# A change to a kernel

A Trainium2 kernel in Tile. Each change is traced through the code before it is run; then its result is given, and at the end why.

## The inputs

The reference program's inputs, by name, type and shape:

~~~text
x: float32 [32, 128, 128]
ctx_1024: float32 [32, 77, 128]
mask_1x1xSxS2_ik0: int32 [1, 1, 128, 77]
L0_xattn_W_q: float32 [128, 128]
L0_xattn_b_q: float32 [128]
L0_xattn_W_k: float32 [128, 128]
L0_xattn_b_k: float32 [128]
L0_xattn_W_v: float32 [128, 128]
L0_xattn_b_v: float32 [128]
L0_xattn_W_o: float32 [128, 128]
L0_xattn_b_o: float32 [128]
L0_ffn_Wp: float32 [128, 128]
L0_ffn_sim_matrix: float32 [8, 128]
L0_ffn_temperature: float32 []
L0_ffn_W1: float32 [8, 128, 512]
L0_ffn_b1: float32 [8, 512]
L0_ffn_W2: float32 [8, 512, 128]
L0_ffn_b2: float32 [8, 128]
~~~

## The kernel

This version passes the check below. Parts that the changes do not touch are left out, as marked.

~~~python
import math
from contextlib import ExitStack
import concourse.bass as bass
import concourse.tile as tile
from concourse import mybir
from concourse.masks import make_identity
from concourse._compat import with_exitstack
F32 = mybir.dt.float32
I32 = mybir.dt.int32
U32 = mybir.dt.uint32
BF16 = mybir.dt.bfloat16
AF = mybir.ActivationFunctionType
ALU = mybir.AluOpType
AX = mybir.AxisListType
PSUM = bass.MemoryType.PSUM
P = 128
NB = 32
S = 128
SK = 77
D = 128
H = 16
DK = D // H
G = 4
J = H // G
E = 8
F = 512
FC = F // P
BB = 4
NBLK = NB // BB
TB = BB * S
W = 256
WH = W // P
LIST = NB * S
NT = (2 * NB * S + E * (W - 1)) // W
EARLY = 5
NT1 = -(-(2 * EARLY * TB - E * (W - 1)) // W)
NT2 = NT - NT1
ROW = D + 1
NPART = 3 * H
SCALE = 1.0 / math.sqrt(DK)
WCOLS = F + FC * D + FC + D
AHEAD = 3
ZR = 8
FAR = 1 << 20
EPS_LN = 1e-5
EPS_L2SQ = 1e-24
NEG = -3e38
@with_exitstack
def kernel_body(
    ctx: ExitStack,
    tc: tile.TileContext,
    x: bass.AP,
# ... lines 53 to 70 left out
):
    nc = tc.nc
    cpool = ctx.enter_context(tc.tile_pool(name="const", bufs=1))
    keep = ctx.enter_context(tc.tile_pool(name="keep", bufs=1))
    ctx.enter_context(tc.manual_schedule())
    def const_load(shape, src, name, eng):
        t = cpool.tile(shape, F32, name=name)
        eng.dma_start(out=t, in_=src)
        return t
    wkT = const_load([D, D], wkT_d, "wkT", nc.scalar)
    wqT = const_load([D, D], wqT_d, "wqT", nc.scalar)
    bk = const_load([D, 1], bk_d, "bk", nc.scalar)
    mask_sb = cpool.tile([S, SK], I32, name="mask_sb")
# ... lines 84 to 86 left out
    def load_block():
        i = len(x2)
        x2.append(keep.tile([S, BB, D], F32, name=f"x2_{i}"))
        nc.sync.dma_start(
            out=x2[i], in_=x[i * BB : (i + 1) * BB].rearrange("b s d -> s b d")
        )
        ctxT.append(cpool.tile([D, BB * SK], F32, name=f"ctxT{i}"))
        nc.sync.dma_start(out=ctxT[i], in_=ctxT_d[:, i * BB * SK : (i + 1) * BB * SK])
# ... lines 95 to 97 left out
    idle = cpool.tile([P, 512], BF16, name="idle")
    nc.vector.memset(idle, 0.0)
    ident = cpool.tile([P, P], F32, name="ident")
    make_identity(nc, ident)
    neghalf = cpool.tile([P, NB], F32, name="neghalf")
    nc.gpsimd.memset(neghalf, -0.5)
    ones_bf = cpool.tile([P, P], BF16, name="ones_bf")
    nc.gpsimd.memset(ones_bf, 1.0)
    before = cpool.tile([P, P], BF16, name="before")
    nc.gpsimd.affine_select(
        before, ones_bf, pattern=[[1, P]], compare_op=ALU.is_gt, fill=0.0,
        base=0, channel_multiplier=-1,
    )
    sel = cpool.tile([P, H, SK], BF16, name="sel")
# ... lines 112 to 116 left out
    seen = cpool.tile([S, SK], F32, name="seen")
    nc.vector.memset(seen, NEG)
    zeros = cpool.tile([S, SK], F32, name="zeros")
    nc.vector.memset(zeros, 0.0)
    ones_k = cpool.tile([SK, SK], F32, name="ones_k")
    nc.vector.memset(ones_k, 1.0)
    wo = cpool.tile([P, 2, D], F32, name="wo")
    nc.gpsimd.memset(wo, 0.0)
    warm = cpool.tile([P, 1], F32, name="warm")
    nc.scalar.activation(warm, wo[:, 0, 0:1], AF.Sqrt)
    eps_ln = cpool.tile([P, 1], F32, name="eps_ln")
    nc.vector.memset(eps_ln, EPS_LN)
    ident_bf = cpool.tile([P, P], BF16, name="ident_bf")
    nc.vector.tensor_copy(ident_bf, ident)
    headmask = cpool.tile([P, J], F32, name="headmask")
# ... lines 132 to 137 left out
    lower = cpool.tile([P, 1], F32, name="lower")
# ... lines 139 to 144 left out
    upper = cpool.tile([P, 1], F32, name="upper")
    nc.vector.tensor_scalar(upper, lower, -1.0, 1.0, op0=ALU.mult, op1=ALU.add)
    hsel = cpool.tile([NPART, H], F32, name="hsel")
# ... lines 148 to 150 left out
    bqs = cpool.tile([D, 1], F32, name="bqs")
    def iota(shape, pattern, name, base=0, channel=0):
        t = cpool.tile(shape, F32, name=name)
        nc.gpsimd.iota(
            t, pattern=pattern, base=base, channel_multiplier=channel,
            allow_small_or_imprecise_dtypes=True,
        )
        return t
    vblks = []
    def clear_values():
        v = cpool.tile([SK, BB, H, 4 * DK], F32, name=f"vblk{len(vblks)}")
        nc.gpsimd.memset(v, 0.0)
        fields = v.rearrange("k b (a c h) e -> k b a c h e", a=2, h=2)
        for a in range(2):
            for h in range(2):
                at0 = 2 * DK * h + DK * (1 - a)
                nc.gpsimd.memset(fields[:, :, a, :, h, at0 : at0 + DK], 1.0)
        vblks.append(v)
    top = keep.tile([P, NB, 2], F32, name="top")
    nsq = keep.tile([P, NB], F32, name="nsq")
    run = keep.tile([P, E], F32, name="run")
    lists = nc.dram_tensor("lists", (E * LIST, ROW), F32, kind="Internal").ap()
    wall = nc.dram_tensor("wall", (E, P, WCOLS), F32, kind="Internal").ap()
    both = nc.dram_tensor("both", (2 * NB * S, D), F32, kind="Internal").ap()
    def unordered(ins, group):
        tc.declare_no_dep(ins.ins, group=group, reason="rows differ")
        tc.add_to_no_dep_group(group, ins.ins)
    def beyond(ins):
        tc.declare_no_dep(ins.ins, group="first tiles", reason="slots behind theirs")
        tc.add_to_no_dep_group("later slots", ins.ins)
    def behind(ins, product):
        if product is not None:
            tc.add_manual_dep(
                ins.ins, product.ins.name,
                mybir.DependencyInfo(
                    mybir.DependencyClass.Sync, mybir.DependencyReason.SCHED_ONLY
                ),
                reason="in step with TensorE",
            )
    def inverse_root(pool, out, v, tag):
        n = v.shape[-1]
        nc.gpsimd.tensor_tensor(out, v, neghalf[:, :n], ALU.pow)
        t = pool.tile([P, n], F32, tag=tag, name=tag)
        nc.gpsimd.tensor_tensor(t, out, out, ALU.mult)
        nc.gpsimd.tensor_tensor(t, t, v, ALU.mult)
        nc.gpsimd.tensor_scalar(t, t, -0.5, 1.5, op0=ALU.mult, op1=ALU.add)
        nc.gpsimd.tensor_tensor(out, out, t, ALU.mult)
    att = ExitStack()
    a1 = ctx.enter_context(tc.tile_pool(name="att1", bufs=1))
    p2 = ctx.enter_context(tc.tile_pool(name="att2", bufs=2))
    p3 = ctx.enter_context(tc.tile_pool(name="att3", bufs=3))
    psum = att.enter_context(tc.tile_pool(name="psum", bufs=1, space=PSUM))
    psA01 = psum.tile([P, 2, 512], F32, name="psA01")
    psA2 = psum.tile([P, 512], F32, name="psA2")
    psA3 = psum.tile([P, 512], F32, name="psA3")
    psB01 = psum.tile([P, 2, 512], F32, name="psB01")
    psB2 = psum.tile([P, 512], F32, name="psB2")
    psB3 = psum.tile([P, 512], F32, name="psB3")
    psA = [psA01[:, 0, :], psA01[:, 1, :], psA2, psA3]
    psB = [psB01[:, 0, :], psB01[:, 1, :], psB2, psB3]
    zrow = cpool.tile([P, ZR * ROW], F32, name="zrow")
    def clear(n):
        nc.sync.dma_start(
            out=lists[n * P * ZR : (n + 1) * P * ZR, :].rearrange("(p n) c -> p (n c)", n=ZR),
            in_=zrow,
        )
    made = {}
    def load_output():
        made["woT"] = const_load([D, D], woT_d, "woT", nc.sync)
        with nc.allow_non_contiguous_dma(reason="one column"):
            made["bv"] = const_load([D, 1], bv_d.rearrange("a d -> d a"), "bv", nc.sync)
        made["bo"] = const_load([P, D], bo_d.to_broadcast([P, D]), "bo", nc.sync)
        for n in range(H):
            a, m = divmod(n, H // 2)
            nc.sync.dma_start(
                out=wo[2 * DK * m + DK * a : 2 * DK * m + DK * (a + 1), a, :],
                in_=woT_d[n * DK : (n + 1) * DK, :],
            )
    def load_gate():
        made["wpT"] = const_load([D, D], wpT_d, "wpT", nc.sync)
        made["sim"] = const_load([E, D], sim_d, "sim", nc.sync)
        made["temp"] = const_load([P, 1], temp_d.to_broadcast([P, 1]), "temp", nc.sync)
        made["b2T"] = const_load([D, E], b2T_d, "b2T", nc.sync)
    def output_bias(bank):
        bvs = a1.tile([D, P], F32, name="bvs")
        nc.vector.tensor_copy(bvs, made["bv"].to_broadcast([D, P]))
        nc.tensor.matmul(bank[:, :D], bvs, made["woT"], start=True, stop=True)
        made["bias"] = a1.tile([P, D], F32, name="bias")
        nc.vector.tensor_tensor(made["bias"], bank[:, :D], made["bo"], ALU.add)
    def add_bias(i):
        nc.gpsimd.tensor_tensor(
            x2[i], x2[i], made["bias"].unsqueeze(1).to_broadcast([P, BB, D]), ALU.add
        )
    def expert_bias(bank):
        nc.tensor.transpose(bank[:E, :D], made["b2T"], ident)
        made["b2"] = a1.tile([E, D], F32, name="b2")
        nc.vector.tensor_copy(made["b2"], bank[:E, :D])
    def lay_out(e):
        if e < E:
# ... lines 250 to 253 left out
            )
            return
        with nc.allow_non_contiguous_dma(reason="a few bytes a partition, once"):
            nc.sync.dma_start(
                out=wall[:, :, F + FC * D : F + FC * D + FC].rearrange("e p c -> p e c"),
# ... lines 259 to 264 left out
    def similarity_norms():
        sq = a1.tile([E, D], F32, name="simsq")
        nc.vector.tensor_tensor(sq, made["sim"], made["sim"], ALU.mult)
        sn = a1.tile([P, 1], F32, name="simnorm")
        nc.vector.memset(sn, 1.0)
        nc.vector.tensor_reduce(sn[:E], sq, AX.X, ALU.add)
        nc.vector.tensor_scalar(sn[:E], sn[:E], EPS_L2SQ, None, op0=ALU.max)
        rn = a1.tile([P, 1], F32, name="simroot")
        inverse_root(a1, rn, sn, "simroot_t")
        made["rn"] = rn
    def similarities():
        made["simn"] = a1.tile([E, D], F32, name="simn")
        rtemp = a1.tile([P, 1], F32, name="rtemp")
        nc.vector.reciprocal(rtemp, made["temp"])
        nc.vector.tensor_scalar(
            made["simn"], made["sim"], made["rn"][:E], rtemp[:E], op0=ALU.mult, op1=ALU.mult
        )
    def turn_gate(bank):
        nc.tensor.transpose(bank[:, :E], made["simn"], ident[:E, :E])
        nc.tensor.transpose(bank[:, E : E + D], made["wpT"], ident)
        made["simT"] = a1.tile([D, E], F32, name="simT")
        nc.vector.tensor_copy(made["simT"], bank[:, :E])
        made["wp"] = a1.tile([D, D], F32, name="wp")
        nc.vector.tensor_copy(made["wp"], bank[:, E : E + D])
    def join_gate(bank):
        wps = made["wps"] = a1.tile([D, D + E], F32, name="wps")
        nc.vector.tensor_copy(wps[:, :D], made["wpT"])
        nc.tensor.matmul(bank[:, :E], made["wp"], made["simT"], start=True, stop=True)
        nc.vector.tensor_copy(wps[:, D:], bank[:, :E])
    mvs, inv, shift = {}, {}, {}
    def mv_of(k):
        if k not in mvs:
            mvs[k] = p2.tile([S, 2, BB, 2], F32, tag="mv", name="mv")
        return mvs[k]
    def stats(mv, src):
        st = p3.tile([S, nc.vector.BN_STATS_DIM], F32, tag="st", name="st")
        nc.vector.bn_stats(st, src)
        nc.vector.bn_aggr(mv, st)
    def stats1(i, b):
        stats(mv_of(i - 3)[:, 1, b, :], x2[i][:, b, :])
    def roots(k):
        lo, hi = (0 if k >= 0 else BB), (2 * BB if k + 3 < NBLK else BB)
        mv = mvs[k].rearrange("s a b c -> s (a b) c")
        ve = p2.tile([P, 2 * BB], F32, tag="ve", name="ve")
        rs = p2.tile([P, 2 * BB], F32, tag="rs", name="rs")
        sh = p2.tile([P, 2 * BB], F32, tag="sh", name="sh")
        cols = slice(lo, hi)
        nc.gpsimd.tensor_scalar(ve[:, cols], mv[:, cols, 1], EPS_LN, None, op0=ALU.add)
        inverse_root(p2, rs[:, cols], ve[:, cols], "rs_t")
        nc.gpsimd.tensor_tensor(sh[:, cols], mv[:, cols, 0], rs[:, cols], ALU.mult)
        nc.gpsimd.tensor_scalar(sh[:, cols], sh[:, cols], -1.0, None, op0=ALU.mult)
        inv[k], shift[k] = rs, sh
    def normed(dst, i, b, k, second):
        c = b + (0 if second else BB)
        nc.scalar.activation(
            dst, x2[i][:, b, :], AF.Identity,
            bias=shift[k][:, c : c + 1], scale=inv[k][:, c : c + 1],
        )
    xns, xnTs, qs, ks, kblks = {}, {}, {}, {}, {}
    def norm1(i):
        xns[i] = p2.tile([S, BB, D], F32, tag="xn", name="xn")
        for b in range(BB):
            normed(xns[i][:, b, :], i, b, i - 3, False)
    def turn1(i, bank):
        for b in range(BB):
            nc.tensor.transpose(bank[:, b * S : (b + 1) * S], xns[i][:, b, :], ident)
        xnTs[i] = p2.tile([D, TB], F32, tag="xnT", name="xnT")
        nc.scalar.copy(xnTs[i], bank)
    def project_q(i, bank):
        nc.tensor.matmul(bank, wqT, xnTs[i], start=True, stop=True)
        qs[i] = p2.tile([D, TB], F32, tag="q", name="q")
        nc.scalar.activation(qs[i], bank, AF.Identity, bias=bqs, scale=SCALE)
    def project_k(i, bank):
        nc.tensor.matmul(bank[:, : BB * SK], wkT, ctxT[i], start=True, stop=True)
        ks[i] = p2.tile([D, BB, SK], F32, tag="k", name="k")
        nc.scalar.activation(
            ks[i].rearrange("d b k -> d (b k)"), bank[:, : BB * SK], AF.Identity, bias=bk
        )
    def spread_k(i):
        kblks[i] = p2.tile([D, BB, J, SK], F32, tag="kblk", name="kblk")
        for j in range(J):
            nc.scalar.activation(
                kblks[i][:, :, j, :], ks[i], AF.Copy, scale=headmask[:, j : j + 1]
            )
    def project_v(i, bank):
        for b in range(BB):
            nc.tensor.matmul(
                bank[:SK, b * D : (b + 1) * D], ctxT[i][:, b * SK : (b + 1) * SK], wvT,
                start=True, stop=True,
            )
        src = bank[:SK].rearrange("k (b a c h d) -> k b a c h d", b=BB, a=2, h=2, d=DK)
        dst = vblks[i % 2].rearrange("k b (a c h) e -> k b a c h e", a=2, h=2)
        for a in range(2):
            for h in range(2):
# ... lines 359 to 361 left out
                )
    mxs, parts, pTs, cTs, sums, quotients, scores, turned = ({} for _ in range(8))
    def maxima(t):
        i, b = divmod(t, BB)
        for g in range(G):
            nc.tensor.matmul(
                psA[g][:, : J * SK], ident_bf, maskq.rearrange("s j k -> s (j k)"),
                start=True, stop=False,
            )
        for g in range(G):
            rows = slice(32 * g, 32 * g + 32)
            scores[t] = nc.tensor.matmul(
                psA[g][:, : J * SK],
                qs[i][rows, b * S : (b + 1) * S],
                kblks[i][rows, b].rearrange("d j k -> d (j k)"),
                start=False, stop=True,
            )
        mxs[t] = p3.tile([S, H], F32, tag="mx", name="mx")
# ... lines 380 to 390 left out
    def split(t):
        p = p3.tile([S, 3, H], BF16, tag="parts", name="parts")
        r = p3.tile([S, H], F32, tag="rest", name="rest_m")
        nc.gpsimd.tensor_copy(p[:, 0, :], mxs[t])
        nc.gpsimd.tensor_tensor(r, mxs[t], p[:, 0, :], ALU.subtract)
        nc.gpsimd.tensor_copy(p[:, 1, :], r)
        nc.gpsimd.tensor_tensor(p[:, 2, :], r, p[:, 1, :], ALU.subtract)
        parts[t] = p
    def turn_parts(t):
        turned[t] = nc.tensor.matmul(
            psA[3][:NPART, :S], parts[t].rearrange("s n h -> s (n h)"), ident_bf,
            start=True, stop=True,
        )
        nc.scalar.copy(adds[t % 3][:NPART], psA[3][:NPART, :S])
    def exponentials(t):
        i, b = divmod(t, BB)
        for j in range(J):
            for g in range(G):
                rows = slice(32 * g, 32 * g + 32)
                nc.tensor.matmul(
                    psB[g][:SK, j * S : (j + 1) * S],
                    kblks[i][rows, b, j, :],
                    qs[i][rows, b * S : (b + 1) * S],
                    start=(j == 0), stop=False,
                )
        for g in range(G):
            for j in range(J):
                nc.tensor.matmul(
                    psB[g][:SK, j * S : (j + 1) * S], sel[: NPART + SK, g * J + j, :],
                    adds[t % 3], start=False, stop=(j == J - 1),
                )
        pTs[t] = p2.tile([SK, H, S], F32, tag="pT", name="pT")
        nc.scalar.activation(
            pTs[t][:, : 2 * J, :].rearrange("k (g j) s -> k g (j s)", g=2),
            psB01[:SK], AF.Exp,
        )
        for g in (2, 3):
            nc.scalar.activation(
                pTs[t][:, g * J : (g + 1) * J, :].rearrange("k j s -> k (j s)"),
                psB[g][:SK], AF.Exp,
            )
    def context(t):
        i, b = divmod(t, BB)
        pc = psB[0][:, : 2 * S].rearrange("p (a s) -> p a s", a=2)
        for a in range(2):
            for h in range(2):
                for c in range(4):
                    n = a * (H // 2) + 2 * c + h
                    sums[t] = nc.tensor.matmul(
                        pc[32 * c : 32 * c + 32, a, :], vblks[i % 2][:, b, n, :],
                        pTs[t][:, n, :], start=(h == 0), stop=(h == 1),
                    )
        cs = p2.tile([P, 2, S], F32, tag="cs", name="cs")
        nc.scalar.copy(cs, pc)
        dn = p2.tile([P, S], F32, tag="dn", name="dn")
        nc.scalar.activation(dn, pc[:, 0, :], AF.Copy, scale=upper)
        nc.vector.scalar_tensor_tensor(
            dn, cs[:, 1, :], lower, dn, op0=ALU.mult, op1=ALU.add
        )
        nc.vector.reciprocal(dn, dn)
        quotients[t] = cs, dn
    def divide(t):
        cs, dn = quotients[t]
        rd = p2.tile([P, S], F32, tag="rd", name="rd")
        nc.vector.stream_shuffle(rd, dn, [p ^ DK for p in range(32)])
        cTs[t] = p2.tile([P, 2, S], F32, tag="cT", name="cT")
        nc.vector.tensor_tensor(
            cTs[t], cs, rd.unsqueeze(1).to_broadcast([P, 2, S]), ALU.mult
        )
    def output(t):
        i, b = divmod(t, BB)
        po = psA[1][:, :D]
        for a in range(2):
            nc.tensor.matmul(
                po, cTs[t][:, a, :], wo[:, a, :], start=(a == 0), stop=(a == 1)
            )
        nc.vector.tensor_tensor(x2[i][:, b, :], po, x2[i][:, b, :], ALU.add)
        stats(mv_of(i)[:, 0, b, :], x2[i][:, b, :])
    rows, xn2Ts, gates, hots, picks, places, slots = ({} for _ in range(7))
    def norm2(k):
        rows[k] = p2.tile([P, 2, BB, ROW], F32, tag="rows", name="rows")
        nc.gpsimd.iota(
            rows[k][:, :, :, D : D + 1].bitcast(I32),
            pattern=[[1, 2], [2 * S, BB], [0, 1]],
            base=2 * S * BB * k, channel_multiplier=2,
        )
        for b in range(BB):
            normed(rows[k][:, 0, b, :D], k, b, k, True)
        nc.scalar.copy(rows[k][:, 1, :, :D], rows[k][:, 0, :, :D])
    def turn2(k, bank):
        for b in range(BB):
            nc.tensor.transpose(bank[:, b * S : (b + 1) * S], rows[k][:, 0, b, :D], ident)
        xn2Ts[k] = p2.tile([D, TB], F32, tag="xn2T", name="xn2T")
        nc.scalar.copy(xn2Ts[k], bank)
    def project_gate(k, h, bank):
        if h == 0:
            gates[k] = p2.tile([P, BB, E], F32, tag="gate", name="gate")
        pp = bank[:, : 2 * (D + E)].rearrange("s (b e) -> s b e", b=2)
        for b in range(2):
            c = 2 * h + b
            nc.tensor.matmul(
                pp[:, b, :], xn2Ts[k][:, c * S : (c + 1) * S], made["wps"], start=True, stop=True
            )
        for b in range(2):
            junk = p2.tile([S, D], F32, tag="junk", name="junk")
# ... lines 496 to 501 left out
    def choose(k, h):
        gate = gates[k]
        if h == 0:
            bests[k] = p2.tile([P, BB, E], F32, tag="best", name="best")
            ats[k] = p2.tile([P, BB, E], U32, tag="at", name="at")
        for b in (2 * h, 2 * h + 1):
            nc.vector.max(bests[k][:, b, :], gate[:, b, :])
            nc.vector.max_index(ats[k][:, b, :], bests[k][:, b, :], gate[:, b, :])
    def mark(k):
        nc.vector.tensor_copy(top[:, k * BB : (k + 1) * BB, :], bests[k][:, :, 0:2])
        atf = p2.tile([P, BB, 2], F32, tag="atf", name="atf")
        nc.vector.tensor_copy(atf, ats[k][:, :, 0:2])
        hot = p2.tile([P, BB, 2, E], F32, tag="hot", name="hot")
# ... lines 515 to 520 left out
        pick = p2.tile([P, BB, E], BF16, tag="pick", name="pick")
        nc.vector.tensor_tensor(pick, hot[:, :, 0, :], hot[:, :, 1, :], ALU.max)
        hots[k], picks[k] = hot, pick
    def scale_chosen():
        nc.gpsimd.tensor_scalar(nsq, nsq, EPS_L2SQ, None, op0=ALU.max)
        rn = keep.tile([P, NB], F32, name="rn")
        inverse_root(keep, rn, nsq, "rn_t")
        nc.gpsimd.tensor_tensor(
            top, top, rn.unsqueeze(2).to_broadcast([P, NB, 2]), ALU.mult
        )
    def count(k, bank):
        pick = picks[k]
        before_ps, all_ps = bank[:, : BB * E], bank[:, 256 : 256 + E]
        nc.tensor.matmul(
            before_ps, before, pick.rearrange("p b e -> p (b e)"), start=True, stop=False
        )
        for b in range(BB - 1):
            nc.tensor.matmul(
                before_ps[:, (b + 1) * E :].rearrange("p (n e) -> p n e", e=E),
                ones_bf,
                pick[:, b : b + 1, :].to_broadcast([P, BB - 1 - b, E]),
                start=False, stop=(b == BB - 2),
            )
        for b in range(BB):
            nc.tensor.matmul(
                all_ps, ones_bf, pick[:, b, :], start=(b == 0), stop=(b == BB - 1)
            )
        places[k] = p2.tile([P, BB, E], F32, tag="place", name="place")
        nc.vector.tensor_tensor(
            places[k],
            before_ps.rearrange("p (b e) -> p b e", e=E),
            run.unsqueeze(1).to_broadcast([P, BB, E]),
            ALU.add,
        )
        nc.vector.tensor_tensor(run, all_ps, run, ALU.add)
    def slot_of(k):
        hot = hots[k]
        for n in range(2):
            nc.gpsimd.tensor_tensor(hot[:, :, n, :], hot[:, :, n, :], places[k], ALU.mult)
        slotf = p2.tile([P, BB, 2], F32, tag="slotf", name="slotf")
        nc.vector.tensor_reduce(
            slotf.rearrange("p b k -> p (b k)"),
            hot.rearrange("p b k e -> p (b k) e"), AX.X, ALU.add,
        )
        slots[k] = p2.tile([P, BB, 2], U32, tag="slot", name="slot")
        nc.vector.tensor_scalar(slots[k], slotf, float(FAR), None, op0=ALU.add)
    def send(k, lo, hi, after=None):
        for n in range(lo, hi):
            b, c = divmod(n, 2)
            ins = nc.gpsimd.indirect_dma_start(
                out=lists,
                out_offset=bass.IndirectOffsetOnAxis(ap=slots[k][:, b, c : c + 1], axis=0),
                in_=rows[k][:, c, b, :],
                in_offset=None,
                bounds_check=E * LIST - 1,
                oob_is_err=False,
            )
            unordered(ins, "lists")
# ... lines 579 to 582 left out
    def keep_going(n):
        for _ in range(n):
            nc.tensor.matmul(psA[3], idle[:, :P], idle, start=True, stop=True)
    def roots_of(i):
        mv = mvs[i - 3].rearrange("s a b c -> s (a b) c")[:, BB:]
        ve = a1.tile([P, BB], F32, name=f"first_ve{i}")
        rs = a1.tile([P, 2 * BB], F32, name=f"first_rs{i}")
        sh = a1.tile([P, 2 * BB], F32, name=f"first_sh{i}")
        nt = a1.tile([P, BB], F32, name=f"first_nt{i}")
        r = rs[:, BB:]
        nc.scalar.activation(r, mv[:, :, 1], AF.Sqrt, bias=eps_ln)
        def rest():
            nc.vector.tensor_scalar(ve, mv[:, :, 1], EPS_LN, None, op0=ALU.add)
            nc.vector.reciprocal(r, r)
            nc.vector.tensor_tensor(nt, r, r, ALU.mult)
            nc.vector.tensor_tensor(nt, nt, ve, ALU.mult)
            nc.vector.tensor_scalar(nt, nt, -0.5, 1.5, op0=ALU.mult, op1=ALU.add)
            nc.vector.tensor_tensor(r, r, nt, ALU.mult)
            nc.vector.scalar_tensor_tensor(
                sh[:, BB:], mv[:, :, 0], -1.0, r, op0=ALU.mult, op1=ALU.mult
            )
            inv[i - 3], shift[i - 3] = rs, sh
        return rest
    clear_values()
    keep_going(7)
    project_k(0, psB[2])
    for b in range(BB):
        stats1(0, b)
    first = roots_of(0)
    spread_k(0)
    nc.vector.copy_predicated(seen, mask_sb, zeros)
    first()
    xns[0] = p2.tile([S, BB, D], F32, tag="xn", name="xn")
    for b in range(BB):
        nc.vector.tensor_scalar(
            xns[0][:, b, :], x2[0][:, b, :],
            inv[-3][:, BB + b : BB + b + 1], shift[-3][:, BB + b : BB + b + 1],
            op0=ALU.mult, op1=ALU.add,
        )
    keep_going(6)
    nc.tensor.transpose(psA[0][:SK, :S], seen, ident)
    keep_going(2)
    for b in range(BB):
        nc.tensor.transpose(psB[0][:, b * S : (b + 1) * S], xns[0][:, b, :], ident)
    xnTs[0] = p2.tile([D, TB], F32, tag="xnT", name="xnT")
    nc.vector.tensor_copy(xnTs[0], psB[0])
    nc.vector.tensor_scalar(bqs, bq, SCALE, None, op0=ALU.mult)
    keep_going(2)
    project_q(0, psB[1])
    for b in range(BB):
        stats1(1, b)
    second = roots_of(1)
    nc.scalar.activation(warm, warm, AF.Exp)
    maskq = cpool.tile([S, J, SK], BF16, name="maskq")
    nc.vector.tensor_copy(maskq, seen.unsqueeze(1).to_broadcast([S, J, SK]))
    seenT = a1.tile([SK, S], F32, name="seenT")
    nc.vector.tensor_copy(seenT, psA[0][:SK, :S])
    vis = a1.tile([SK, S], F32, name="vis")
    nc.vector.tensor_scalar(vis, seenT, -1.0, None, op0=ALU.is_ge)
    nc.tensor.matmul(psA[1][:SK, :S], ones_k, vis, start=True, stop=True)
    keep_going(2)
    nc.vector.reciprocal(vis, psA[1][:SK, :S])
    second()
    maskT = a1.tile([SK, S], BF16, name="maskT")
# ... lines 647 to 649 left out
    nc.vector.tensor_scalar(
        sel[:NPART], hsel.unsqueeze(2).to_broadcast([NPART, H, SK]), -1.0, None,
        op0=ALU.mult,
    )
    load_block()
    load_output()
    load_gate()
    adds = []
    for n in range(3):
        m = a1.tile([NPART + SK, S], BF16, name=f"adds{n}")
        nc.sync.dma_start(out=m[NPART:], in_=maskT)
        adds.append(m)
    tb = ctx.enter_context(tc.tile_pool(name="tab", bufs=1))
    taken = tb.tile([P, E], F32, name="taken")
    upto = tb.tile([P, E, E], F32, name="upto")
    where, voids = [], []
    def set_up():
        made["iota_e"] = iota([P, E], [[1, E]], "iota_e")
        made["iota_t"] = iota([P, NT2], [[1, NT2]], "iota_t")
        made["iota_w"] = iota([P, WH], [[P, WH]], "iota_w", channel=1)
        made["begin"] = iota([P, E], [[LIST, E]], "begin", base=-FAR)
        nc.vector.tensor_copy(run, made["begin"])
        nc.vector.tensor_tensor(
            upto,
            made["iota_e"].unsqueeze(1).to_broadcast([P, E, E]),
            made["iota_e"].unsqueeze(2).to_broadcast([P, E, E]),
            ALU.is_le,
        )
    def table(name, nt, rest):
        def new(shape, what, dtype=F32):
            return tb.tile(shape, dtype, name=what + name)
        def by_tile(t):
            return t.unsqueeze(2).to_broadcast([P, nt, E])
        def by_expert(t):
            return t.unsqueeze(1).to_broadcast([P, nt, E])
        count = new([P, E], "count")
        nc.vector.tensor_tensor(count, run, made["begin"], ALU.subtract)
        yield
        whole_i = new([P, E], "whole_i", I32)
        nc.vector.tensor_scalar(
            whole_i, count, float(W - 1 if rest else 0), None, op0=ALU.add
        )
        yield
        nc.vector.tensor_scalar(
            whole_i, whole_i, int(math.log2(W)), None, op0=ALU.arith_shift_right
        )
        yield
        tiles = new([P, E], "tiles")
        nc.vector.tensor_copy(tiles, whole_i)
        yield
        if rest:
            nc.vector.tensor_tensor(tiles, tiles, taken, ALU.subtract)
            yield
        to = new([P, E, E], "to")
        nc.vector.tensor_tensor(
            to, upto, tiles.unsqueeze(1).to_broadcast([P, E, E]), ALU.mult
        )
        yield
        cum = new([P, E], "cum")
        nc.vector.tensor_reduce(cum, to, AX.X, ALU.add)
        yield
        past = new([P, nt, E], "past")
        nc.vector.tensor_tensor(
            past, by_expert(cum), by_tile(made["iota_t"][:, :nt]), ALU.is_le
        )
        yield
        of = new([P, nt], "of")
        nc.vector.tensor_reduce(of, past, AX.X, ALU.add)
        yield
        nc.vector.tensor_tensor(past, past, by_expert(tiles), ALU.mult)
        yield
        skip = new([P, nt], "skip")
        nc.vector.tensor_reduce(skip, past, AX.X, ALU.add)
        yield
        nc.vector.tensor_tensor(skip, made["iota_t"][:, :nt], skip, ALU.subtract)
        yield
        w = new([P, nt, 2], "where", I32)
        if rest:
            own = new([P, nt, E], "own")
            nc.vector.tensor_tensor(own, by_expert(made["iota_e"]), by_tile(of), ALU.is_equal)
            yield
            has = new([P, nt, E], "has")
            nc.vector.tensor_tensor(has, own, by_expert(count), ALU.mult)
            yield
            left = new([P, nt], "left")
            nc.vector.tensor_reduce(left, has, AX.X, ALU.add)
            yield
            nc.vector.tensor_tensor(own, own, by_expert(taken), ALU.mult)
            yield
            before_it = new([P, nt], "before_it")
            nc.vector.tensor_reduce(before_it, own, AX.X, ALU.add)
            yield
            nc.vector.tensor_tensor(skip, skip, before_it, ALU.add)
            yield
            nc.vector.scalar_tensor_tensor(
                skip, of, float(E), skip, op0=ALU.is_lt, op1=ALU.mult
            )
            yield
            nc.vector.tensor_scalar(of, of, float(E - 1), None, op0=ALU.min)
            yield
            nc.vector.scalar_tensor_tensor(
                left, skip, -float(W), left, op0=ALU.mult, op1=ALU.add
            )
            yield
        else:
            nc.vector.tensor_tensor(taken, cum, tiles, ALU.subtract)
            yield
            nc.vector.tensor_scalar(
                taken, taken, -1.0, float(nt), op0=ALU.mult, op1=ALU.add
            )
            yield
            nc.vector.tensor_scalar(taken, taken, 0.0, None, op0=ALU.max)
            yield
            nc.vector.tensor_tensor(taken, taken, tiles, ALU.min)
            yield
        nc.vector.tensor_copy(w[:, :, 0], of)
        yield
        nc.vector.tensor_scalar(skip, skip, float(W), None, op0=ALU.mult)
        yield
        nc.vector.scalar_tensor_tensor(
            w[:, :, 1], of, float(LIST), skip, op0=ALU.mult, op1=ALU.add
        )
        where.extend(w[:, t, :] for t in range(nt))
        yield
        if rest:
            void = new([P, nt, WH], "void")
            nc.vector.tensor_tensor(
                void,
                left.unsqueeze(2).to_broadcast([P, nt, WH]),
                made["iota_w"].unsqueeze(1).to_broadcast([P, nt, WH]),
                ALU.is_le,
            )
            yield
            voidi = new([P, nt, WH], "voidi", I32)
            nc.vector.tensor_scalar(voidi, void, float(FAR), None, op0=ALU.mult)
            voids.extend(voidi[:, t, :] for t in range(nt))
            yield
    def go_on(steps, n=None):
        for at, _ in enumerate(steps):
            if at + 1 == n:
                return
    w_pool = ctx.enter_context(tc.tile_pool(name="weights", bufs=AHEAD + 1))
    x_pool = ctx.enter_context(tc.tile_pool(name="slots", bufs=AHEAD + 1))
    h_pool = ctx.enter_context(tc.tile_pool(name="h", bufs=3))
    f3 = ctx.enter_context(tc.tile_pool(name="ffn3", bufs=3))
    y_pool = ctx.enter_context(tc.tile_pool(name="y", bufs=12))
    l_pool = ctx.enter_context(tc.tile_pool(name="last", bufs=6))
    fetched, turned_rows, hidden, goes, ys = {}, {}, {}, {}, {}
    def fetch(t):
        e = nc.values_load(
            where[t][0:1, 0:1], engines=[mybir.EngineType.SP], min_val=0, max_val=E - 1
        )
        s0 = nc.values_load(
            where[t][0:1, 1:2], engines=[mybir.EngineType.SP],
            min_val=0, max_val=E * LIST - W,
        )
        xt = x_pool.tile([P, WH, ROW], F32, tag="xt", name="xt")
        ins = nc.sync.dma_start(
            out=xt, in_=lists[bass.ds(s0, W), :].rearrange("(h p) c -> p h c", p=P)
        )
        if t < NT1:
            tc.declare_no_dep(ins.ins, group="later slots", reason="slots before theirs")
            tc.add_to_no_dep_group("first tiles", ins.ins)
        w = w_pool.tile([P, WCOLS], F32, tag="w", name="w")
        nc.sync.dma_start(
            out=w, in_=wall[bass.ds(e, 1)].rearrange("a p c -> p (a c)")
        )
        fetched[t] = xt, w
    def turn(t):
        px = ps_x.tile([D, WH, P], F32, tag="px", name="px")
        for h in range(WH):
            nc.tensor.transpose(px[:, h, :], fetched[t][0][:, h, :D], ident)
        xT = f3.tile([D, W], F32, tag="xT", name="xT")
        nc.vector.tensor_copy(xT, px.rearrange("d h p -> d (h p)"))
        turned_rows[t] = xT
    def destination(t):
        to = y_pool.tile([P, WH], I32, tag="to", name="to")
        nc.vector.tensor_scalar(
            to, fetched[t][0][:, :, D].bitcast(I32), 2 * NB * S - 1, None,
            op0=ALU.bitwise_and,
        )
        if t >= NT1:
            nc.vector.tensor_tensor(to, to, voids[t - NT1], ALU.bitwise_or)
        goes[t] = to
    def first_product(t, c):
        w = fetched[t][1]
        ph = ps_h.tile([P, W], F32, tag="ph", name="ph")
        product = nc.tensor.matmul(
            ph, w[:, c * P : (c + 1) * P], turned_rows[t], start=True, stop=True
        )
        nc.scalar.activation(
            hidden[t][:, c, :], ph, AF.Gelu,
            bias=w[:, F + FC * D + c : F + FC * D + c + 1],
        )
        return product
    def second_product(t, h, c, py):
        w = fetched[t][1]
        return nc.tensor.matmul(
            py[:, h, :],
            hidden[t][:, c, h * P : (h + 1) * P],
            w[:, F + c * D : F + (c + 1) * D],
            start=(c == 0), stop=(c == FC - 1),
        )
    def results(t, py):
        ys[t] = y_pool.tile([P, WH, D], F32, tag="y", name="y")
        nc.vector.tensor_tensor(
            ys[t], py,
            fetched[t][1][:, F + FC * D + FC :].unsqueeze(1).to_broadcast([P, WH, D]),
            ALU.add,
        )
    def scatter(t, h, after):
        ins = nc.gpsimd.indirect_dma_start(
            out=both,
            out_offset=bass.IndirectOffsetOnAxis(
                ap=goes[t][:, h : h + 1].bitcast(U32), axis=0
            ),
            in_=ys[t][:, h, :],
            in_offset=None,
            bounds_check=2 * NB * S - 1,
            oob_is_err=False,
        )
        unordered(ins, "both")
        behind(ins, after)
    table1 = table("1", NT1, False)
    table2 = table("2", NT2, True)
    for t in range(NB + 3):
        i, r = divmod(t, BB)
        k = i - 2
        def block(n):
            return 0 <= n < NBLK
# ... lines 880 to 896 left out
        if r in (1, 2) and block(i + 2):
            for b in (0, 1):
                stats1(i + 2, 2 * (r - 1) + b)
        if r == 2 and block(k):
            choose(k, 0)
        if t == 2 or (r == 0 and 0 < i < NBLK):
            add_bias(i)
        if r == 3:
# ... lines 905 to 933 left out
        if 0 <= t - 9 <= E:
            lay_out(t - 9)
        if r == 0 and block(k):
            turn2(k, psA2)
        if r == 1 and block(k):
            project_gate(k, 0, psA2)
        if r == 2 and block(i + 1):
            project_q(i + 1, psA2)
        if 0 <= t - 3 < NB:
# ... lines 943 to 947 left out
        if 0 <= t - 2 < NB:
            context(t - 2)
        if r == 1 and block(i + 1):
            turn1(i + 1, psB2)
        if r == 1 and block(k):
            project_gate(k, 1, psB3)
        if r == 2 and block(i + 1):
            project_k(i + 1, psB2)
        if r == 3 and block(i + 1):
            project_v(i + 1, psB2)
        if t == 0:
            project_v(0, psB2)
        if r == 3 and block(k):
            count(k, psB3)
        if 0 <= t - 2 < NB:
            divide(t - 2)
        if t >= (EARLY + 2) * BB:
            go_on(table1, 4)
    go_on(table1)
    for t in range(AHEAD):
        fetch(t)
    att.close()
    ps_x = ctx.enter_context(tc.tile_pool(name="ps_x", bufs=1, space=PSUM))
    ps_h = ctx.enter_context(tc.tile_pool(name="ps_h", bufs=4, space=PSUM))
    ps_y = ctx.enter_context(tc.tile_pool(name="ps_y", bufs=2, space=PSUM))
    ps_g = ctx.enter_context(tc.tile_pool(name="ps_g", bufs=1, space=PSUM))
    lent = ps_g.tile([P, 512], F32, name="lent")
    k = NBLK - 1
    turn(0)
    held = []
    sends = {0: [(k - 2, 6), (k - 2, 7)]}
    for t in range(1, 5):
        sends[t] = [(k - 1, n) for n in (2 * t - 2, 2 * t - 1)]
    for t in range(5, 9):
        sends[t] = [(k, n) for n in (2 * t - 10, 2 * t - 9)]
    for t in range(NT + 1):
        if t == 0:
            roots(k)
            choose(k - 1, 0)
            choose(k - 1, 1)
            mark(k - 1)
        if t == 1:
            norm2(k)
            slot_of(k - 1)
        if t == 2:
            turn2(k, lent)
        if t == 3:
            project_gate(k, 0, lent)
        if t == 4:
            choose(k, 0)
            choose(k, 1)
            mark(k)
        if t == 5:
            slot_of(k)
        if t == 12:
            scale_chosen()
        if t + AHEAD < NT:
            fetch(t + AHEAD)
        if t < NT:
            destination(t)
            hidden[t] = h_pool.tile([P, FC, W], F32, tag="hT", name="hT")
        if t > 0:
            py = ps_y.tile([P, WH, D], F32, tag="py", name="py")
        for c in range(FC):
            if t < NT:
                product = first_product(t, c)
            if c == 1 and t + 1 < NT:
                turn(t + 1)
            if t > 0:
                for n in range(c * WH, (c + 1) * WH):
                    product = second_product(t - 1, n // FC, n % FC, py)
            if c in ((0, 2) if t < 9 or t % 2 == 0 else (0, 1, 3)):
                if t in sends:
                    b, n = sends[t].pop(0)
                    send(b, n, n + 1, product)
                elif held:
                    scatter(*held.pop(0), product)
        if t == 0:
            count(k - 1, lent)
        if t == 3:
            project_gate(k, 1, lent)
        if t == 4:
            count(k, lent)
        if t > 0:
            results(t - 1, py)
            held += [(t - 1, h) for h in range(WH)]
        if 5 <= t <= 8:
            go_on(table2, 9 if t < 8 else None)
    for n in held:
        scatter(*n, None)
    prob = keep.tile([P, 2, NB], F32, name="prob")
    nc.vector.tensor_tensor(prob[:, 1, :], top[:, :, 1], top[:, :, 0], ALU.subtract)
    nc.scalar.activation(prob[:, 1, :], prob[:, 1, :], AF.Exp)
    nc.vector.tensor_scalar(prob[:, 0, :], prob[:, 1, :], 1.0, None, op0=ALU.add)
    nc.vector.reciprocal(prob[:, 0, :], prob[:, 0, :])
    nc.vector.tensor_tensor(prob[:, 1, :], prob[:, 1, :], prob[:, 0, :], ALU.mult)
    results_of = []
    for i in range(NBLK):
        yb = l_pool.tile([S, BB, 2, D], F32, tag="yb", name="yb")
        nc.sync.dma_start(
            out=yb.rearrange("p b k d -> p b (k d)"),
            in_=both[2 * TB * i : 2 * TB * (i + 1), :].rearrange(
                "(b p k) d -> p b (k d)", p=S, k=2
            ),
# ... lines 1052 to 1070 left out
def kernel(**inputs):
    import numpy as _np
    import concourse.bacc as _bacc
    import concourse.tile as _tile
    from concourse import mybir as _mybir
    from concourse.bass_utils import run_bass_kernel_spmd as _run
    a = {k: _np.asarray(v) for k, v in inputs.items()}
    att, ffn = "L0_xattn_", "L0_ffn_"
    laid = {
        "x": a["x"],
        "ctxT": a["ctx_1024"].transpose(2, 0, 1).reshape(D, NB * SK),
        "mask": a["mask_1x1xSxS2_ik0"].reshape(S, SK),
        "wqT": a[att + "W_q"].T,
        "bq": a[att + "b_q"].reshape(D, 1),
        "wkT": a[att + "W_k"].T,
        "bk": a[att + "b_k"].reshape(D, 1),
        "wvT": a[att + "W_v"].T,
        "bv": a[att + "b_v"].reshape(1, D),
        "woT": a[att + "W_o"].T,
        "bo": a[att + "b_o"].reshape(1, D),
        "wpT": a[ffn + "Wp"].T,
        "sim": a[ffn + "sim_matrix"],
# ... lines 1093 to 1097 left out
    }
    nc = _bacc.Bacc("TRN2", target_bir_lowering=False, num_devices=1)
    arrays, args = {}, []
    for name, v in laid.items():
        v = _np.ascontiguousarray(v)
        arrays[f"in_{name}_dram"] = v
        args.append(
            nc.dram_tensor(
# ... lines 1106 to 1108 left out
    args.append(
        nc.dram_tensor("out_0_dram", (NB, S, D), _mybir.dt.float32, kind="ExternalOutput").ap()
# ... lines 1111 to 1116 left out
~~~

## The check

Each version is built for the chip and then run in the instruction-level simulator with its race detector on. The run must end, and the outputs must be finite and agree with the reference within bounds. A version can fail by a data race, a semaphore race, a deadlock, NaN or inf, wrong values, a read of memory that it has not written, or a refusal by the build. The simulator fills memory that was never written with NaN and refuses most reads of bytes that still belong to an earlier tile. Tile gives a tile its slot at its first write; tiles of one tag take their slots in the order in which the code first writes them, while other ready work may be reordered; a deadlock over slots is found when the kernel is built. The race detector takes semaphore waits and drains, with what follows from them, as order. Queue order serves between TensorE's matmuls and transposes, except in the row-tile case below; on another engine it does not order a compute instruction's write after an earlier compute instruction's read, whatever the distance. It also counts as data races, when nothing orders them, two engines on one PSUM bank and 32-partition quadrant, reads included; two matmuls from different row tiles of one tiling mode into one bank and quadrant; and two Pool instructions in which different Q7 cores both read or both write the same 16 partitions, the cores being counted from each operand's start partition. A wait on an engine's compute instruction covers its earlier compute instructions. Most reads of SBUF or PSUM bytes last written under another tensor's name are refused, padding included.

## Change 1, to the kernel above

~~~diff
--- before.py
+++ after.py
@@ -35,6 +35,7 @@
 EARLY = 5
 NT1 = -(-(2 * EARLY * TB - E * (W - 1)) // W)
 NT2 = NT - NT1
+MAYBE = 36
 ROW = D + 1
 NPART = 3 * H
 SCALE = 1.0 / math.sqrt(DK)
@@ -199,6 +200,13 @@
     a1 = ctx.enter_context(tc.tile_pool(name="att1", bufs=1))
     p2 = ctx.enter_context(tc.tile_pool(name="att2", bufs=2))
     p3 = ctx.enter_context(tc.tile_pool(name="att3", bufs=3))
+    tb = ctx.enter_context(tc.tile_pool(name="tab", bufs=1))
+    w_pool = ctx.enter_context(tc.tile_pool(name="weights", bufs=AHEAD + 1))
+    x_pool = ctx.enter_context(tc.tile_pool(name="slots", bufs=AHEAD + 1))
+    h_pool = ctx.enter_context(tc.tile_pool(name="h", bufs=4))
+    f3 = ctx.enter_context(tc.tile_pool(name="ffn3", bufs=3))
+    y_pool = ctx.enter_context(tc.tile_pool(name="y", bufs=12))
+    pa = att.enter_context(tc.tile_pool(name="att4", bufs=2))
     psum = att.enter_context(tc.tile_pool(name="psum", bufs=1, space=PSUM))
     psA01 = psum.tile([P, 2, 512], F32, name="psA01")
     psA2 = psum.tile([P, 512], F32, name="psA2")
@@ -322,26 +330,26 @@
         )
     xns, xnTs, qs, ks, kblks = {}, {}, {}, {}, {}
     def norm1(i):
-        xns[i] = p2.tile([S, BB, D], F32, tag="xn", name="xn")
+        xns[i] = pa.tile([S, BB, D], F32, tag="xn", name="xn")
         for b in range(BB):
             normed(xns[i][:, b, :], i, b, i - 3, False)
     def turn1(i, bank):
         for b in range(BB):
             nc.tensor.transpose(bank[:, b * S : (b + 1) * S], xns[i][:, b, :], ident)
-        xnTs[i] = p2.tile([D, TB], F32, tag="xnT", name="xnT")
+        xnTs[i] = pa.tile([D, TB], F32, tag="xnT", name="xnT")
         nc.scalar.copy(xnTs[i], bank)
     def project_q(i, bank):
         nc.tensor.matmul(bank, wqT, xnTs[i], start=True, stop=True)
-        qs[i] = p2.tile([D, TB], F32, tag="q", name="q")
+        qs[i] = pa.tile([D, TB], F32, tag="q", name="q")
         nc.scalar.activation(qs[i], bank, AF.Identity, bias=bqs, scale=SCALE)
     def project_k(i, bank):
         nc.tensor.matmul(bank[:, : BB * SK], wkT, ctxT[i], start=True, stop=True)
-        ks[i] = p2.tile([D, BB, SK], F32, tag="k", name="k")
+        ks[i] = pa.tile([D, BB, SK], F32, tag="k", name="k")
         nc.scalar.activation(
             ks[i].rearrange("d b k -> d (b k)"), bank[:, : BB * SK], AF.Identity, bias=bk
         )
     def spread_k(i):
-        kblks[i] = p2.tile([D, BB, J, SK], F32, tag="kblk", name="kblk")
+        kblks[i] = pa.tile([D, BB, J, SK], F32, tag="kblk", name="kblk")
         for j in range(J):
             nc.scalar.activation(
                 kblks[i][:, :, j, :], ks[i], AF.Copy, scale=headmask[:, j : j + 1]
@@ -419,7 +427,7 @@
                     psB[g][:SK, j * S : (j + 1) * S], sel[: NPART + SK, g * J + j, :],
                     adds[t % 3], start=False, stop=(j == J - 1),
                 )
-        pTs[t] = p2.tile([SK, H, S], F32, tag="pT", name="pT")
+        pTs[t] = pa.tile([SK, H, S], F32, tag="pT", name="pT")
         nc.scalar.activation(
             pTs[t][:, : 2 * J, :].rearrange("k (g j) s -> k g (j s)", g=2),
             psB01[:SK], AF.Exp,
@@ -440,9 +448,9 @@
                         pc[32 * c : 32 * c + 32, a, :], vblks[i % 2][:, b, n, :],
                         pTs[t][:, n, :], start=(h == 0), stop=(h == 1),
                     )
-        cs = p2.tile([P, 2, S], F32, tag="cs", name="cs")
+        cs = pa.tile([P, 2, S], F32, tag="cs", name="cs")
         nc.scalar.copy(cs, pc)
-        dn = p2.tile([P, S], F32, tag="dn", name="dn")
+        dn = pa.tile([P, S], F32, tag="dn", name="dn")
         nc.scalar.activation(dn, pc[:, 0, :], AF.Copy, scale=upper)
         nc.vector.scalar_tensor_tensor(
             dn, cs[:, 1, :], lower, dn, op0=ALU.mult, op1=ALU.add
@@ -451,9 +459,9 @@
         quotients[t] = cs, dn
     def divide(t):
         cs, dn = quotients[t]
-        rd = p2.tile([P, S], F32, tag="rd", name="rd")
+        rd = pa.tile([P, S], F32, tag="rd", name="rd")
         nc.vector.stream_shuffle(rd, dn, [p ^ DK for p in range(32)])
-        cTs[t] = p2.tile([P, 2, S], F32, tag="cT", name="cT")
+        cTs[t] = pa.tile([P, 2, S], F32, tag="cT", name="cT")
         nc.vector.tensor_tensor(
             cTs[t], cs, rd.unsqueeze(1).to_broadcast([P, 2, S]), ALU.mult
         )
@@ -612,7 +620,7 @@
     spread_k(0)
     nc.vector.copy_predicated(seen, mask_sb, zeros)
     first()
-    xns[0] = p2.tile([S, BB, D], F32, tag="xn", name="xn")
+    xns[0] = pa.tile([S, BB, D], F32, tag="xn", name="xn")
     for b in range(BB):
         nc.vector.tensor_scalar(
             xns[0][:, b, :], x2[0][:, b, :],
@@ -624,7 +632,7 @@
     keep_going(2)
     for b in range(BB):
         nc.tensor.transpose(psB[0][:, b * S : (b + 1) * S], xns[0][:, b, :], ident)
-    xnTs[0] = p2.tile([D, TB], F32, tag="xnT", name="xnT")
+    xnTs[0] = pa.tile([D, TB], F32, tag="xnT", name="xnT")
     nc.vector.tensor_copy(xnTs[0], psB[0])
     nc.vector.tensor_scalar(bqs, bq, SCALE, None, op0=ALU.mult)
     keep_going(2)
@@ -659,7 +667,6 @@
         m = a1.tile([NPART + SK, S], BF16, name=f"adds{n}")
         nc.sync.dma_start(out=m[NPART:], in_=maskT)
         adds.append(m)
-    tb = ctx.enter_context(tc.tile_pool(name="tab", bufs=1))
     taken = tb.tile([P, E], F32, name="taken")
     upto = tb.tile([P, E, E], F32, name="upto")
     where, voids = [], []
@@ -751,6 +758,9 @@
                 left, skip, -float(W), left, op0=ALU.mult, op1=ALU.add
             )
             yield
+            many = made["many"] = new([P, 1], "many", I32)
+            nc.vector.tensor_copy(many, cum[:, E - 1 :])
+            yield
         else:
             nc.vector.tensor_tensor(taken, cum, tiles, ALU.subtract)
             yield
@@ -788,12 +798,6 @@
         for at, _ in enumerate(steps):
             if at + 1 == n:
                 return
-    w_pool = ctx.enter_context(tc.tile_pool(name="weights", bufs=AHEAD + 1))
-    x_pool = ctx.enter_context(tc.tile_pool(name="slots", bufs=AHEAD + 1))
-    h_pool = ctx.enter_context(tc.tile_pool(name="h", bufs=3))
-    f3 = ctx.enter_context(tc.tile_pool(name="ffn3", bufs=3))
-    y_pool = ctx.enter_context(tc.tile_pool(name="y", bufs=12))
-    l_pool = ctx.enter_context(tc.tile_pool(name="last", bufs=6))
     fetched, turned_rows, hidden, goes, ys = {}, {}, {}, {}, {}
     def fetch(t):
         e = nc.values_load(
@@ -967,6 +971,7 @@
     for t in range(AHEAD):
         fetch(t)
     att.close()
+    l_pool = ctx.enter_context(tc.tile_pool(name="last", bufs=8))
     ps_x = ctx.enter_context(tc.tile_pool(name="ps_x", bufs=1, space=PSUM))
     ps_h = ctx.enter_context(tc.tile_pool(name="ps_h", bufs=4, space=PSUM))
     ps_y = ctx.enter_context(tc.tile_pool(name="ps_y", bufs=2, space=PSUM))
@@ -980,7 +985,7 @@
         sends[t] = [(k - 1, n) for n in (2 * t - 2, 2 * t - 1)]
     for t in range(5, 9):
         sends[t] = [(k, n) for n in (2 * t - 10, 2 * t - 9)]
-    for t in range(NT + 1):
+    def tile_of(t, goes_on):
         if t == 0:
             roots(k)
             choose(k - 1, 0)
@@ -1001,17 +1006,17 @@
             slot_of(k)
         if t == 12:
             scale_chosen()
-        if t + AHEAD < NT:
+        if goes_on and t + AHEAD < NT:
             fetch(t + AHEAD)
-        if t < NT:
+        if goes_on:
             destination(t)
             hidden[t] = h_pool.tile([P, FC, W], F32, tag="hT", name="hT")
         if t > 0:
             py = ps_y.tile([P, WH, D], F32, tag="py", name="py")
         for c in range(FC):
-            if t < NT:
+            if goes_on:
                 product = first_product(t, c)
-            if c == 1 and t + 1 < NT:
+            if c == 1 and goes_on and t + 1 < NT:
                 turn(t + 1)
             if t > 0:
                 for n in range(c * WH, (c + 1) * WH):
@@ -1030,11 +1035,27 @@
             count(k, lent)
         if t > 0:
             results(t - 1, py)
-            held += [(t - 1, h) for h in range(WH)]
+            held.extend((t - 1, h) for h in range(WH))
         if 5 <= t <= 8:
             go_on(table2, 9 if t < 8 else None)
-    for n in held:
-        scatter(*n, None)
+    def wind_up(t):
+        tile_of(t, False)
+        while held:
+            scatter(*held.pop(0), None)
+    for t in range(MAYBE):
+        tile_of(t, True)
+    many = nc.values_load(made["many"][0:1, 0:1], min_val=0, max_val=NT2)
+    def reach(t):
+        if t == NT:
+            return wind_up(t)
+        waiting = list(held)
+        with tc.If(many > t - NT1) as more:
+            tile_of(t, True)
+            reach(t + 1)
+        held[:] = waiting
+        with more.Else():
+            wind_up(t)
+    reach(MAYBE)
     prob = keep.tile([P, 2, NB], F32, name="prob")
     nc.vector.tensor_tensor(prob[:, 1, :], top[:, :, 1], top[:, :, 0], ALU.subtract)
     nc.scalar.activation(prob[:, 1, :], prob[:, 1, :], AF.Exp)
~~~

### Trace

1. The hunks, in order:
 - `MAYBE = 36` is a new constant.
 - Pools `tb`, `w_pool`, `x_pool`, `h_pool` (3 to 4 bufs), `f3` and `y_pool` open earlier. A new pool `pa` (2 bufs) is put on `att`.
 - Tags xn, xnT, q, k, kblk, pT, cs, dn, rd, cT move from `p2` to `pa`.
 - `many`, I32 [P, 1], is copied from `cum[:, E - 1 :]` in the second table.
 - `l_pool` opens after `att.close()`, 6 to 8 bufs.
 - The tile loop becomes `tile_of(t, goes_on)`. It runs 36 times without condition, then in nested `tc.If` blocks through `reach`, with `wind_up` in each Else.

2. Constants. NT = (8192 + 2040) // 256 = 39. NT1 = ceil((5120 - 2040) / 256) = 13. NT2 = 26. `reach(36)` tests `many > 23`, `reach(37)` tests `many > 24`, `reach(38)` tests `many > 25`, and `reach(39)` winds up. Three Ifs nest.

3. Does `many` count the right thing? In the second table `tiles` is whole tiles rounded up less `taken`, and `upto[a, b]` is b <= a, so `cum[E-1]` is the sum of the remaining tiles. The first 13 tiles are all taken: 5120 entries leave at least 12.03, so at least 13 full tiles. Tile t >= 13 exists exactly when many > t - 13, which is the test. The sum lies between 32 - 13 = 19 and 26, inside `min_val=0, max_val=NT2`.

4. Is `many` written before the load? `new([P, 1], "many", I32)` is named "many2" in the bufs=1 pool. VectorE writes it from fp32 SBUF, a legal converting copy. `go_on(table2, None)` at t = 8 exhausts the generator, while the load follows t = 35. `made["many"][0:1, 0:1]` reads partition 0 of a fully written column. The load names no engine list, unlike `fetch`, which suits a branch whose arms use TensorE, ScalarE, VectorE and GpSimd.

5. Does one more yield delay `where`? The pieces are 9, 9, 9 and then the remainder at t = 8. `where[13]` is first needed by `fetch(13)` at t = 10. No delay reaches it.

6. Pool `pa` closes at `att.close()`. Is one of its tiles used later? After it come `turn`, `roots`, `choose`, `mark`, `norm2`, `turn2`, `project_gate`, `count` and `slot_of`. Their printed tiles (ve, rs, rs_t, sh, rows, xn2T, gate, junk, best, at, atf, hot, pick, place, slotf, slot) stay in `p2`, and those of `turn` are in `ps_x` and `f3`. The prologue's `xns[0]` and `xnTs[0]` moved along with `norm1` and `turn1`, so no tag is split. `pa` is the last SBUF pool opened before the close, so its space can be given back in stack order.

7. Space. Per buffer `pa` holds 2048*3 + 1248 (k, padded) + 4928 + 8192 + 1024 + 512 + 512 + 1024 = 23584 B, so 47168 B for two; these bytes came out of `p2`. During attention the growth is 4096 B for one more `hT`, and `many` adds a small padded tile, while `l_pool` (24576 B for yb alone) is absent. Afterwards `l_pool` needs 32768 B for yb and 47168 B are free. Both phases are below the old total. `yb` is fully written by its DMA before use, so old `pa` bytes are not read under its name by the printed lines.

8. Python scope in `tile_of`. `product` and `py` are locals. With `goes_on` False and t >= 36, `second_product` sets `product` at c = 0 before the scatter uses it. `held += ` would make `held` local, but the line is now `held.extend`. `k` is NBLK - 1 at every call, since `reach` ends before later loops.

9. Snapshots in `reach`. `waiting = list(held)` and `held[:] = waiting` restore the list for Else. The dict `ys` is overwritten: `results(35)` runs in If(36) and again in Else(36), each before its scatter in its branch. `ys[34]` is written only at t = 35, so Else reads the right tile. `goes` and `hidden` for t are made only in the If side; Else(t) uses t - 1. `behind` ties a scatter to a product of its own branch.

10. The backlog `held`: 16 entries after t = 8. Each odd t from 9 scatters three and adds two; even t breaks even. There are 14 odd values up to 35, so 2 remain: both halves of tile 34. At 36 two scatter; at 37 the two of tile 35 go and the third call finds `held` empty; every Else empties the list.

11. Slots across branches. `hidden[35]` is read in If(36) and in Else(36), and Else(36) is traced after the whole nest, so its release may come only there. Are slots exhausted inside? `hidden[36]`, `[37]` and `[38]` are allocated in the nest, each held until its own Else: 35, 36, 37, 38 make four, and `h_pool` now has 4. This fits exactly.

12. The other tags by the same count. `w`: `fetch(38)` is issued at t = 35 and waits for w[34], whose last reads are unconditional in t = 35; 35..38 fill 4 slots and no fetch lies inside an If since 36 + 3 = 39. `xt` likewise. `xT`: 36 is written at t = 35 and read only in If(36), so 3 bufs suffice. `to`: 34..38, five of 12. `y`: 34..38 plus one Else version at a time, below 12. `py`, `ph` and `px` are used within one `tile_of`, and px's reader follows its transposes at once. No slot cycle appears.

13. Values when a branch is not taken. Tiles past the count had `voids` of FAR in every row, hence no row written by the bounds check. Skipping them leaves `both` the same. In Else(36) tiles 36 to 38 are fetched but unread, which harms nothing.

14. Order after the branches. The `both` loads follow scatters of either side; their waits, and semaphore balance between the two sides, are Tile's to make. The Trainium skill does not say how its branch ends are synchronised. Semaphores are not written by hand here.

15. Weighing. The riskiest new access is `hidden[36..38]` within the nest while `hidden[35]` is still owed to Else(36); `bufs=4` closes it. The second is reuse of `pa` bytes by `yb`, tracked as tile memory. The remaining doubt is branch handling by the builder under manual order. The forecast is a pass.

Verdict before the run: it passes the check (chance of passing: 73 in 100).

### Result

The version passed the check. It also gave the right result on a Trainium2 chip.

## Why change 1 passed

A near version deadlocked:

~~~text
DeadlockException: Deadlock detected!
Tile hT_6791 (needed by I-6787, BassTileConditionalBlock from kernel.py::1051) is waiting for a slot of tag 'hT' (without tag= or offset=, a tile's tag is its name) of pool 'h' (bufs=3); only 2 of that tag's slots are held (by hT_6696, hT_6752), but this control-flow block can't start until as many are free as its body uses.
If the tiles on a line above must be live at the same time, raise bufs= for their tag or give some of them another tag.
  line 1132, in kernel: with _tile.TileContext(nc) as tc:
~~~

From that version to this one (the hunks that bear on the fault; 9 others are left out):

~~~diff
--- before.py
+++ after.py
@@ -201,4 +201,11 @@
     p2 = ctx.enter_context(tc.tile_pool(name="att2", bufs=2))
     p3 = ctx.enter_context(tc.tile_pool(name="att3", bufs=3))
+    tb = ctx.enter_context(tc.tile_pool(name="tab", bufs=1))
+    w_pool = ctx.enter_context(tc.tile_pool(name="weights", bufs=AHEAD + 1))
+    x_pool = ctx.enter_context(tc.tile_pool(name="slots", bufs=AHEAD + 1))
+    h_pool = ctx.enter_context(tc.tile_pool(name="h", bufs=4))
+    f3 = ctx.enter_context(tc.tile_pool(name="ffn3", bufs=3))
+    y_pool = ctx.enter_context(tc.tile_pool(name="y", bufs=12))
+    pa = att.enter_context(tc.tile_pool(name="att4", bufs=2))
     psum = att.enter_context(tc.tile_pool(name="psum", bufs=1, space=PSUM))
     psA01 = psum.tile([P, 2, 512], F32, name="psA01")
@@ -793,10 +799,4 @@
             if at + 1 == n:
                 return
-    w_pool = ctx.enter_context(tc.tile_pool(name="weights", bufs=AHEAD + 1))
-    x_pool = ctx.enter_context(tc.tile_pool(name="slots", bufs=AHEAD + 1))
-    h_pool = ctx.enter_context(tc.tile_pool(name="h", bufs=3))
-    f3 = ctx.enter_context(tc.tile_pool(name="ffn3", bufs=3))
-    y_pool = ctx.enter_context(tc.tile_pool(name="y", bufs=12))
-    l_pool = ctx.enter_context(tc.tile_pool(name="last", bufs=6))
     fetched, turned_rows, hidden, goes, ys = {}, {}, {}, {}, {}
     def fetch(t):
~~~

The place most easily broken is `hidden` across the nested blocks. `reach` traces the whole nest under `with tc.If(many > t - NT1) as more:` before `wind_up(t)` in `more.Else()`. So `hidden[35]` is still owed to Else(36), and `hidden[36]` and `hidden[37]` to the next two Elses, while the body makes `hidden[36]`, `hidden[37]` and `hidden[38]`. That is four tiles of tag `hT`; `h_pool` with `bufs=4` holds exactly them.

The near version has the same nest with `bufs=3`. Its message says a conditional block "can't start until as many are free as its body uses", with two slots held. That rule comes from the message. Likely the held pair is `hidden[35]` and `hidden[36]`, and the block is If(37), whose body makes 37 and 38: two needed, one free of three. With four, two are free. The message prints ids, not tile numbers, and does not show why the outer If was not reported first, so the pair is not pinned.

The differing lines that decide are `bufs=3` and `bufs=4`. The moved pools and `pa` shift space, which the message does not mention. Values rest on `many`, the remaining-tile sum, and on `held[:] = waiting`, which gives Else its own backlog.

The trace in hindsight. The forecast was right. Step 11 decided it: four `hT` tiles against `bufs=4`, the very tag of the near version's message. One phrase there is false: 36 to 38 "each held until its own Else". `hidden[38]` has no Else; `wind_up(39)` reads it inside If(38). The readers in Elses are Else(36), Else(37) and Else(38) for 35, 36 and 37. The count of four stands. Step 13's "fetched but unread" is false for tile 36: `turn(t + 1)` at t = 35 reads its rows before any branch, as step 12 notes; this is harmless, and only 37 and 38 are wholly unread when Else(36) runs.

Step 7's "Both phases are below the old total" rested partly on left-out lines, since `l_pool` may hold other tags than `yb`; the build settles that the space fits. Step 14 left branch synchronisation open; the check and the separate chip run settle it for the tested inputs. Which tile counts those inputs reached, and so which Elses ran, is not shown.

To carry over. When loop trips move into nested `tc.If` blocks with an Else at each level, look for each tag of which an Else outside a block still reads a tile that the block does not use: count such tiles plus all those that the block uses, and compare with `bufs`: the block must find slots for all that it uses before it starts.
